# A change to a kernel

A Trainium2 kernel in raw Bass. Each change is traced through the code before it is run; then its result is given, and at the end why.

## The inputs

From the reference program:

~~~python
kernel_name = 'mk_lm_tower_d1_tok_ids2048_r4_551424'
~~~

The reference program's inputs, by name, type and shape:

~~~text
x: int32 [4, 512]
L0_tok_W: float32 [32000, 512]
L0_tok_delta_values: float32 [32768]
L0_tok_token_indices: int32 [64]
L0_attn_norm_w: float32 [512]
L0_attn_in_proj_w: float32 [6448, 512]
L0_attn_conv_w: float32 [3072, 4]
L0_attn_conv_b: float32 [3072]
L0_attn_dt_bias: float32 [48]
L0_attn_A_log: float32 [48]
L0_attn_D_param: float32 [48]
L0_attn_inner_norm_w: float32 [3072]
L0_attn_out_proj_w: float32 [512, 3072]
L0_attn_conv_state: float32 [1, 3072, 3]
L0_attn_ssm_state: float32 [1, 48, 128, 64]
L0_ffn_w1: float32 [2048, 512]
L0_ffn_g1: float32 [512]
L0_ffn_w2: float32 [2048, 512]
L0_ffn_g2: float32 [512]
L0_ffn_w3: float32 [512, 2048]
L0_ffn_g3: float32 [2048]
~~~

## The kernel

This version passes the check below. Parts that the changes do not touch are left out, as marked.

~~~python
from contextlib import ExitStack
import numpy as np
import concourse.bass as bass
from concourse import mybir
F32 = mybir.dt.float32
F32R = mybir.dt.float32r
BF16 = mybir.dt.bfloat16
I32 = mybir.dt.int32
ALU = mybir.AluOpType
ACT = mybir.ActivationFunctionType
AX = mybir.AxisListType
P = 128
VOCAB, DIM, TRAINED = 32000, 512, 64
BATCH, SEQ = 4, 512
TOKENS = BATCH * SEQ
TILES = TOKENS // P
KT = DIM // P
HEADS, HEAD, STATE, TAPS = 48, 64, 128, 4
INNER = HEADS * HEAD
GH = 4
GC = GH * HEAD
GROUPS = HEADS // GH
GT = GC // P
CHUNKS = SEQ // P
SLOTS = BATCH * CHUNKS
HIDDEN = 2048
HT = HIDDEN // P
EPS_NORM, EPS_RMS, EPS_BIT = 1e-5, 1e-5, 1e-8
MAGIC = 12582912.0
ATANH_HALF = 0.5493061443340549
RSQRT_GUESS = 1597463007.0
WCOLS = 2048
def newton_rsqrt(eng, sem, count, y, v, t, steps=3):
    def link(ins):
        nonlocal count
        count += 1
        ins.then_inc(sem, 1)
        eng.wait_ge(sem, count)
    link(eng.tensor_scalar(t.bitcast(I32), v.bitcast(I32), 1, None, ALU.logical_shift_right))
    link(eng.tensor_scalar(y.bitcast(I32), t.bitcast(I32), -1.0, RSQRT_GUESS, ALU.mult, ALU.add))
    for _ in range(steps):
        link(eng.tensor_tensor(t, y, y, ALU.mult))
        link(eng.scalar_tensor_tensor(out=t, in0=t, scalar=-0.5, in1=v, op0=ALU.mult, op1=ALU.mult))
        link(eng.scalar_tensor_tensor(out=y, in0=t, scalar=1.5, in1=y, op0=ALU.add, op1=ALU.mult))
    return count
def embed(nc, d, k):
    with ExitStack() as ctx:
        def sb(name, shape, dt=F32):
            return ctx.enter_context(nc.sbuf_tensor(name, shape, dt))
        def sem(name):
            return ctx.enter_context(nc.semaphore(name))
# ... lines 52 to 67 left out
        resid = sb("resid", [P, 2, DIM])
        xs = sb("xs", [P, 2, DIM])
        w_raw = sb("w_raw", [P, 2, WCOLS])
        p_delta = [ctx.enter_context(nc.psum_tensor(f"p_delta{i}", [P, DIM], F32)) for i in range(2)]
        p_xt = [ctx.enter_context(nc.psum_tensor(f"p_xt{i}", [P, KT, P], F32)) for i in range(2)]
        loaded, ids_ready, chain = sem("em_loaded"), sem("em_ids"), sem("em_chain")
# ... lines 74 to 80 left out
        n_w = 3 * HIDDEN * DIM // P // WCOLS
        block = ctx.enter_context(nc.Block())
        @block.sync
        def _(sp):
            sp.dma_start(id_col[:, :], d["id_col"]).then_inc(loaded, 16)
            sp.dma_start(tok[:, :], d["tok"]).then_inc(loaded, 16)
            sp.dma_start(id_row[:, :], d["id_row"].partition_broadcast(TRAINED)).then_inc(loaded, 16)
            sp.dma_start(delta[:, :], d["delta"]).then_inc(loaded, 16)
            sp.dma_start(norm_row[:, :], d["norm_w"].partition_broadcast(P)).then_inc(loaded, 16)
            sp.dma_start(k["ident"][:, :], d["ident"]).then_inc(loaded, 16)
            for n in range(n_w):
                if n >= 2:
                    sp.wait_ge(w_summed, n - 1)
                sp.dma_start(w_raw[:, n % 2, :], d["w_ffn"][n]).then_inc(w_loaded[n % 2], 16)
            for t in range(TILES):
                sp.wait_ge(resid_ready, t + 1)
                sp.dma_start(d["resid"][t], resid[:, t % 2, :]).then_inc(resid_stored[t % 2], 16)
            for i in range(2):
                sp.wait_ge(resid_stored[i], 16 * TILES // 2)
        @block.gpsimd
        def _(pool):
            pool.wait_ge(ids_ready, 1)
            for t in range(TILES):
                pool.indirect_dma_start(out=h0[:, t, :], out_offset=None, in_=d["W"],
                                        in_offset=bass.IndirectOffsetOnAxis(ap=row_id[:, t:t + 1], axis=0)
                                        ).then_inc(gathered, 16)
            for t in range(TILES):
                pool.wait_ge(x1_ready, t + 1)
                if t >= 2:
                    pool.wait_ge(resid_stored[t % 2], 16 * (t // 2))
                pool.tensor_tensor(resid[:, t % 2, :], h0[:, t, :], x1[:, t % 2, :], ALU.add
                                   ).then_inc(resid_ready, 1)
        @block.scalar
        def _(act):
            for n in range(n_w):
                act.wait_ge(w_loaded[n % 2], 16 * (n // 2 + 1))
                act.activation(w_raw[:, n % 2, :], w_raw[:, n % 2, :], ACT.Abs,
                               accum_out=k["w_sum"][:, n:n + 1]).then_inc(w_summed, 1)
            for t in range(TILES):
                act.wait_ge(xt_done, t + 1)
                act.activation(k["x_hi"][:, :, t * P:(t + 1) * P], p_xt[t % 2][:, :, :], ACT.Identity
                               ).then_inc(hi_done, 1)
        @block.tensor
        def _(pe):
            pe.wait_ge(hit_ready, 1)
            for t in range(TILES):
                if t >= 2:
                    pe.wait_ge(added, t - 1)
                pe.matmul(p_delta[t % 2][:, :], hit[:, t * P:(t + 1) * P], delta[:, :],
                          start=True, stop=True).then_inc(delta_done, 1)
            for t in range(TILES):
                pe.wait_ge(xs_ready, t + 1)
                if t >= 2:
                    pe.wait_ge(lo_done, t - 1)
                for j in range(KT):
                    last = pe.transpose(p_xt[t % 2][:, j, :], xs[:, t % 2, j * P:(j + 1) * P],
                                        k["ident"][:, :])
                last.then_inc(xt_done, 1)
# ... lines 139 to 141 left out
            def link(ins):
                nonlocal n
                n += 1
                ins.then_inc(chain, 1)
                dve.wait_ge(chain, n)
# ... lines 147 to 188 left out
def decays(nc, d, k):
    with ExitStack() as ctx:
        def sb(name, shape, dt=F32):
            return ctx.enter_context(nc.sbuf_tensor(name, shape, dt))
        def sem(name):
            return ctx.enter_context(nc.semaphore(name))
        TC = TILES * HEADS
# ... lines 196 to 208 left out
        a_log = sb("a_log", [HEADS, 1])
        neg_a = sb("neg_a", [HEADS, 1])
        neg_mask_f = sb("neg_mask_f", [P, P])
        rows_f = soft[0:10, 0:2 * GH * P].rearrange("r (n c) -> r n c", n=2)
        cols_f = soft[0:10, 2 * GH * P:2 * GH * P + 2 * P].rearrange("r (n c) -> r n c", n=2)
        p_proj = [ctx.enter_context(nc.psum_tensor(f"p_bcd{i}", [P, SEQ], F32)) for i in range(2)]
        p_cb = ctx.enter_context(nc.psum_tensor("p_cb", [P, 4, P], F32))
        p_bt = ctx.enter_context(nc.psum_tensor("p_bt", [P, 4, P], F32))
        p_ct = [ctx.enter_context(nc.psum_tensor(f"p_ct{i}", [P, 512], F32)) for i in range(2)]
        p_cq = [ctx.enter_context(nc.psum_tensor(f"p_cq{i}", [P, 512], F32)) for i in range(2)]
        HC = TC // 2
        loaded, w_hi_done, w_lo_done = sem("bd_loaded"), sem("bd_whi"), sem("bd_wlo")
# ... lines 221 to 223 left out
        cum_ready, hi_ready, lo_ready, stored = sem("bd_cum"), sem("bd_hi"), sem("bd_lo"), sem("bd_stored")
        ct_done, tok_ready, cq_done, diff_ready = sem("bd_ct"), sem("bd_tok"), sem("bd_cq"), sem("bd_diff")
        keep_in, zeroed = sem("bd_keep"), sem("bd_zero")
        block = ctx.enter_context(nc.Block())
        @block.sync
        def _(sp):
            for to, of in ((w_raw[:, :, :], d["w_bcd"]), (dt_bias[:, :], d["dt_bias"]), (a_log[:, :], d["a_log"]),
                           (tri[:, :], d["tri"]),
                           (pick_last[:, :], d["pick_last"]), (neg_mask_f[:, :], d["neg_mask"]),
                           (rows_f, d["rows"]), (cols_f, d["cols"]),
                           (k["d_row"][:, :], d["D"].partition_broadcast(P)),
                           (k["params"][:, :, :], d["params"])):
                sp.dma_start(to, of).then_inc(loaded, 16)
            sp.wait_ge(steps_v, 1)
            sp.dma_start(dt_pre[:, :], d["keep"].partition_broadcast(HEADS)).then_inc(keep_in, 16)
            sp.wait_ge(hi_ready, 1)
            sp.dma_start(d["cum"][0], cum_hi[:, :].bitcast(F32)).then_inc(stored, 16)
            sp.wait_ge(lo_ready, 1)
            sp.dma_start(d["cum"][1], cum_lo[:, :].bitcast(F32)).then_inc(stored, 16)
            sp.wait_ge(stored, 32)
        @block.gpsimd
        def _(pool):
            pool.memset(k["acc"][:, :, :], 0.0).then_inc(zeroed, 1)
        @block.tensor
        def _(pe):
            pe.wait_ge(w_lo_done, 1)
            for n in range(3 * BATCH):
                b, j = n // 3, n % 3
                if n >= 2:
                    m = n - 2
# ... lines 254 to 288 left out
            last.then_inc(cq_done, 1)
        @block.scalar
        def _(act):
            act.wait_ge(loaded, 10 * 16)
            act.activation(w_hi[:, :, :], w_raw[:, :, :], ACT.Identity).then_inc(w_hi_done, 1)
            act.activation(neg_a[:, :], a_log[:, :], ACT.Exp).then_inc(steps_a, 1)
            for b in range(BATCH):
                at = slice(b * SEQ, (b + 1) * SEQ)
                act.wait_ge(proj_done, 3 * b + 1)
                act.activation(b_t[:, at], p_proj[(3 * b) % 2][:, :], ACT.Identity).then_inc(evicted_a, 1)
                act.wait_ge(proj_done, 3 * b + 3)
                act.activation(dt_pre[:, at], p_proj[(3 * b + 2) % 2][0:HEADS, :], ACT.Identity,
                               bias=dt_bias[:, 0:1]).then_inc(evicted_a, 1)
            act.wait_ge(evicted_a, 2 * BATCH)
            act.wait_ge(consts, 4)
            act.activation(soft[:, :], dt_pre[:, :], ACT.Abs).then_inc(steps_a, 1)
            act.wait_ge(steps_a, 2)
            act.activation(soft[:, :], soft[:, :], ACT.Exp, scale=-1.0).then_inc(steps_a, 1)
            act.wait_ge(steps_a, 3)
            act.activation(soft[:, :], soft[:, :], ACT.Ln, bias=1.0).then_inc(steps_a, 1)
            for b in range(BATCH):
                act.wait_ge(bt_done, b + 1)
                act.activation(k["b_tok"][:, b * CHUNKS:(b + 1) * CHUNKS, :], p_bt[:, :, :], ACT.Identity
                               ).then_inc(bt_copied, 1)
            act.wait_ge(cum_ready, 1)
            act.activation(cum_hi[:, :], cum[:, :], ACT.Identity).then_inc(hi_ready, 1)
            act.wait_ge(tok_ready, 2)
            act.activation(k["e_cum"][:, :], cum_tok[:, :], ACT.Exp)
            act.wait_ge(cq_done, 1)
            for h in range(2):
                act.activation(k["e_all"][:, h * HC:(h + 1) * HC], p_cq[h][:, 0:HC], ACT.Exp).then_inc(steps_a, 1)
            act.wait_ge(diff_ready, 2)
            act.activation(k["e_rest"][:, :], k["e_rest"][:, :], ACT.Exp)
        @block.vector
        def _(dve):
            dve.wait_ge(loaded, 10 * 16)
            dve.wait_ge(w_hi_done, 1)
            dve.tensor_tensor(w_lo[:, :, :], w_raw[:, :, :], w_hi[:, :, :], ALU.subtract).then_inc(w_lo_done, 1)
            dve.tensor_copy(k["ident_b"][:, :], k["ident"][:, :]).then_inc(consts, 1)
            dve.tensor_copy(k["neg_mask"][:, :], neg_mask_f[:, :]).then_inc(consts, 1)
            dve.tensor_copy(k["rows"][:, :, :], rows_f).then_inc(consts, 1)
            dve.tensor_copy(k["cols"][:, :, :], cols_f).then_inc(consts, 1)
            for b in range(BATCH):
                dve.wait_ge(proj_done, 3 * b + 2)
                dve.tensor_copy(k["c_t"][:, b * SEQ:(b + 1) * SEQ], p_proj[(3 * b + 1) % 2][:, :]
                                ).then_inc(evicted_v, 1)
            dve.wait_ge(evicted_a, 2 * BATCH)
            dve.wait_ge(steps_a, 4)
            dve.scalar_tensor_tensor(out=soft[:, :], in0=dt_pre[:, :], scalar=0.0, in1=soft[:, :],
                                     op0=ALU.max, op1=ALU.add).then_inc(steps_v, 1)
            dve.wait_ge(steps_v, 1)
            dve.tensor_scalar(soft[:, :], soft[:, :], neg_a[:, 0:1], -1.0, ALU.mult, ALU.mult).then_inc(steps_v, 1)
            dve.wait_ge(steps_v, 2)
            dve.wait_ge(keep_in, 16)
            dve.tensor_tensor_scan(cum[:, :], dt_pre[:, :], soft[:, :], 0.0, ALU.mult, ALU.add).then_inc(cum_ready, 1)
            for b in range(BATCH):
                dve.wait_ge(cb_done, b + 1)
                dve.tensor_tensor(k["cb"][:, b * CHUNKS:(b + 1) * CHUNKS, :], p_cb[:, :, :],
                                  tri[:, :].unsqueeze(1).to_broadcast([P, CHUNKS, P]), ALU.mult
                                  ).then_inc(cb_masked, 1)
            dve.wait_ge(hi_ready, 1)
            dve.tensor_tensor(cum_lo[:, :], cum[:, :], cum_hi[:, :], ALU.subtract).then_inc(lo_ready, 1)
            dve.wait_ge(ct_done, 1)
            for h in range(2):
                dve.tensor_copy(cum_tok[:, h * HC:(h + 1) * HC], p_ct[h][:, 0:HC]).then_inc(tok_ready, 1)
            dve.wait_ge(tok_ready, 2)
            dve.wait_ge(steps_a, 6)
            for h in range(2):
                dve.tensor_tensor(k["e_rest"][:, h * HC:(h + 1) * HC], p_cq[h][:, 0:HC],
                                  cum_tok[:, h * HC:(h + 1) * HC], ALU.subtract).then_inc(diff_ready, 1)
def count(per_group, g, local):
    return g * per_group + local
def mixer(nc, d, k):
    with ExitStack() as ctx:
        def sb(name, shape, dt=F32):
            return ctx.enter_context(nc.sbuf_tensor(name, shape, dt))
        def sem(name):
            return ctx.enter_context(nc.semaphore("mx_" + name))
# ... lines 367 to 390 left out
        def bank(name, shape):
            return ctx.enter_context(nc.psum_tensor(name, shape, F32))
# ... lines 393 to 398 left out
        p_o = bank("p_o", [P, DIM])
        raw_in = [sem(f"raw_in{i}") for i in range(2)]
# ... lines 401 to 406 left out
        raw_done, tap_done = sem("raw"), sem("tap")
# ... lines 408 to 416 left out
        def wait(eng, s, per_group, g, local, unit=1):
            v = count(per_group, g, local)
            if isinstance(v, int) and v <= 0:
                return
            eng.wait_ge(s, v * unit)
        def exists(g, slot):
            return not isinstance(g, int) or 0 <= g * SLOTS + slot < GROUPS * SLOTS
# ... lines 424 to 431 left out
        def kind(s):
            return (s + 4) // 4, s % 4, s % 4 < GT
        def x_count(i, j):
            return GT * i + j + 1
        def state_count(i, q):
            return (CHUNKS - 1) * i + min(q + 1, CHUNKS - 1)
        block = ctx.enter_context(nc.Block())
        @block.sync
        def _(sp):
            def load_weights(g, n, src):
                wait(sp, w_lo_done, 6, g, 4 + n - 2 + 1)
                sp.dma_start(stage[:, n % 2, :], src).then_inc(raw_in[n % 2], 16)
            def load_rows(g, s):
                wait(sp, d_done, 16, g, s - 1)
                at = slice((s % SLOTS) * P, (s % SLOTS + 1) * P)
                gg = g + s // SLOTS
                heads = bass.ds(gg * GH, GH)
                sp.dma_start(k["rows"][0:2, s % 2, :].bitcast(F32).rearrange("r (h t) -> r h t", h=GH),
                             d["cum"][:, heads, at]).then_inc(rows_in[s % 2], 16)
                for part in range(2):
                    sp.dma_start(k["cols"][2 + part * GH:2 + (part + 1) * GH, s % 2, :].bitcast(F32),
                                 d["cum"][part, heads, at]).then_inc(rows_in[s % 2], 16)
            def body(g, s):
                if s == -4:
                    for n in range(2, 6):
                        load_weights(-1, n, d["w_in"][0, n - 2])
                    sp.dma_start(h_first[:, :, :], d["h_first"][0]).then_inc(h_in, 16)
                    for n in range(2):
                        load_rows(0, n)
                if s == 0:
                    for n in range(2):
                        load_weights(g, n, d["w_out"][g, n])
                if 0 <= s and exists(g, s + 2):
                    load_rows(g, s + 2)
                if s in (4, 5, 8, 9) and exists(g, SLOTS):
                    j = (4, 5, 8, 9).index(s)
                    load_weights(g, j + 2, d["w_in"][g + 1, j])
                if s == 14 and exists(g, SLOTS):
                    wait(sp, y_mm, 16, g, 13)
                    wait(sp, hdec_done, 12, g, 10)
                    sp.dma_start(h_first[:, :, :], d["h_first"][g + 1]).then_inc(h_in, 16)
            groups(sp, body)
# ... lines 474 to 635 left out
            def parameters(g):
                dve.tensor_scalar(half[:, :], k["params"][:, bass.ds(g, 1), 0:12], 0.5, None, ALU.mult
                                  ).then_inc(par_done, 1)
                dve.tensor_copy(pad[:, :, 0:TAPS - 1], k["params"][:, bass.ds(g, 1), 12:18]
                                .rearrange("p g (j t) -> p (g j) t", j=GT)).then_inc(par_done, 1)
# ... lines 641 to 644 left out
            def per_head(e, t, g):
                return e[:, bass.ds(g * GH + t * HEADS, GH)].unsqueeze(2).to_broadcast([P, GH, HEAD])
# ... lines 647 to 734 left out
        def _(pool):
            def per_head(e):
                return e.unsqueeze(2).to_broadcast([P, GH, HEAD])
            def body(g, s):
                if not exists(g, s) or s < 0:
                    return
                i, q, t = s // CHUNKS, s % CHUNKS, s % SLOTS
                wait(pool, xtok_done, 8, g, x_count(i, GT - 1))
                wait(pool, yx_done, 16, g, s)
                if s == 0:
                    wait(pool, tables_done, 2, g, 2)
                pool.tensor_tensor(xd[:, :, :], x_tok[:, i % 2, q, :].rearrange("p (h c) -> p h c", h=GH),
                                   per_head(d_now[:, :]), ALU.mult).then_inc(xd_done, 1)
                if q < CHUNKS - 1:
                    if q == 0:
                        state = h_first
                        if i == 0:
                            wait(pool, h_in, 1, g, 1, 16)
                    else:
                        state = h_next
                    wait(pool, h_done, 12, g, state_count(i, q) - 1)
                    pool.tensor_tensor(h_dec[:, :, :], state[:, :, :],
                                       per_head(all_now[:, t, :]), ALU.mult).then_inc(hdec_done, 1)
                wait(pool, ys_done, 16, g, s + 1)
                wait(pool, xd_done, 16, g, s + 1)
                yv = y[:, s % 2, :].rearrange("p (h c) -> p h c", h=GH)
                pool.tensor_tensor(yv, yv, xd[:, :, :], ALU.add).then_inc(yx_done, 1)
            groups(pool, body)
def ffn(nc, d, k):
    with ExitStack() as ctx:
        def sb(name, shape, dt=F32):
            return ctx.enter_context(nc.sbuf_tensor(name, shape, dt))
        def sem(name):
            return ctx.enter_context(nc.semaphore("ff_" + name))
        h1 = k["acc"]
        n_w = 3 * HIDDEN * DIM // P // WCOLS
        per_w = n_w // 3
        NQ = HIDDEN // DIM
        HH = HT // 2
        tern = sb("tern", [P, 3, KT * HIDDEN], BF16)
        raw = sb("ff_raw", [P, 2, WCOLS])
        below = sb("below", [P, WCOLS], BF16)
        resid = sb("ff_resid", [P, 2, DIM])
        ones = sb("ones", [P, P])
        g12 = sb("g12", [P, 2, DIM])
        g3 = sb("g3", [P, HIDDEN])
        stats = sb("ff_stats", [P, TILES, 6])
        mv = sb("ff_mv", [P, TILES, 2])
        names = ("ff_r", "ff_tmp", "ff_v", "ff_rstd", "ff_ms", "ff_rb", "ff_rn", "ff_minus")
        r, tmp, v, rstd, ms, rb, rn, minus_mean = (sb(n, [P, TILES]) for n in names)
        s3, pos, neg, den, ath = (sb(n, [P, 3]) for n in ("s3", "pos", "neg", "den", "ath"))
        sum3 = sb("sum3", [P, 3])
        u12 = sb("u12", [P, 2, DIM])
        size12, top12, scale12 = (sb(n, [P, 2]) for n in ("size12", "top12", "scale12"))
        deq12 = sb("deq12", [P, 2, 2])
# ... lines 790 to 793 left out
        u3 = sb("u3", [P, 2, HIDDEN])
# ... lines 795 to 798 left out
        q3 = sb("q3", [P, HIDDEN], BF16)
        q3_t = sb("q3_t", [P, HT, P], BF16)
        res = sb("res", [P, 2, DIM])
        def bank(name, shape, dt=F32):
            return ctx.enter_context(nc.psum_tensor(name, shape, dt))
# ... lines 804 to 807 left out
        p_o = bank("p_out", [P, DIM])
        loaded, first = sem("loaded"), sem("first")
        resid_in = [sem(f"resid{i}") for i in range(2)]
        raw_in = [sem(f"raw{i}") for i in range(2)]
        h1_done, sums_ready, mean_done, ln_in, ln_done = sem("h1"), sem("sums"), sem("mean"), sem("lnin"), sem("ln")
        below_done, tern_done = sem("below"), sem("tern")
        prep_step, u12_done, deq_done = sem("prep_step"), sem("u12"), sem("deq")
        q12_done, qt_done, qtc_done = sem("q12"), sem("qt"), sem("qtc")
        w12_done, sw_done, h_done = sem("w12"), sem("sw"), sem("h")
        hss_done, u3_ready = sem("hss"), sem("u3r")
        hid_step, u3_done, q3_done = sem("hid_step"), sem("u3"), sem("q3")
        deq3_done = sem("deq3")
        ht_done, htc_done, o_done, res_done = sem("ht"), sem("htc"), sem("o"), sem("res")
        out_done = [sem(f"out{i}") for i in range(2)]
        PREP_STEPS, HIDDEN_STEPS = 6, 16
        def wait(eng, s, per_tile, t, local=0, unit=1):
            g, k_th = t
            value = (2 * per_tile * unit) * g + (per_tile * k_th + local) * unit
            if isinstance(value, int) and value <= 0:
                return
            eng.wait_ge(s, value)
        def tile(t, off):
            return t[0], t[1] + off
        def exists(t):
            return not isinstance(t[0], int) or 0 <= 2 * t[0] + t[1] < TILES
        def number(t):
            return 2 * t[0] + t[1]
        def slots(eng, body):
            for t in range(6):
                body((0, t))
            with eng.Fori(3, TILES // 2 - 1) as g:
                for t in range(2):
                    body((g, t))
            for t in range(TILES - 2, TILES + 3):
                body((0, t))
        block = ctx.enter_context(nc.Block())
        @block.sync
        def _(sp):
            for n in range(2):
                sp.dma_start(resid[:, n % 2, :], d["resid"][n]).then_inc(resid_in[n % 2], 16)
            for n in range(2):
                sp.dma_start(raw[:, n % 2, :], d["w_ffn"][n]).then_inc(raw_in[n % 2], 16)
            sp.dma_start(ones[:, :], d["ones"]).then_inc(loaded, 16)
            for n in range(2):
                sp.dma_start(g12[:, n, :], d["g12"][n].partition_broadcast(P)).then_inc(loaded, 16)
            sp.dma_start(g3[:, :], d["g3"].partition_broadcast(P)).then_inc(loaded, 16)
            for n in range(2, TILES):
                sp.wait_ge(h1_done, n - 1)
                sp.dma_start(resid[:, n % 2, :], d["resid"][n]).then_inc(resid_in[n % 2], 16)
            for n in range(2, n_w):
                sp.wait_ge(tern_done, n - 1)
                sp.dma_start(raw[:, n % 2, :], d["w_ffn"][n]).then_inc(raw_in[n % 2], 16)
            def body(t):
                u = tile(t, -3)
                if exists(u):
                    wait(sp, res_done, 1, u, 1)
                    sp.dma_start(d["out"][bass.ds(number(u) * P, P), :], res[:, u[1] % 2, :]
                                 ).then_inc(out_done[u[1] % 2], 16)
            slots(sp, body)
            for i in range(2):
                sp.wait_ge(out_done[i], 16 * TILES // 2)
        @block.tensor
        def _(pe):
            pe.wait_ge(loaded, 4 * 16)
            pe.wait_ge(sums_ready, 1)
            pe.matmul(p_o[:, 0:3], ones[:, :], sum3[:, :], start=True, stop=True).then_inc(mean_done, 1)
            def turn_inputs(t):
                wait(pe, q12_done, 2, t, 2)
                wait(pe, qtc_done, 1, t)
                for w in range(2):
                    for c in range(KT):
                        last = pe.transpose(p_q[:, w * KT + c, :], q12[:, w, c * P:(c + 1) * P], k["ident_b"][:, :])
                last.then_inc(qt_done, 1)
# ... lines 881 to 902 left out
                                     start=(c == 0), stop=(c == HT - 1))
                last.then_inc(o_done, 1)
            turn_inputs((0, 0))
            pe.wait_ge(ln_in, 1)
            pe.wait_ge(tern_done, 2 * per_w)
            def body(t):
                back = tile(t, -2)
                if isinstance(t[0], int) and t[1] == 2:
                    pe.wait_ge(tern_done, n_w)
                for n in range(NQ):
                    if exists(t):
                        up(t, n)
                    if n < 2 and exists(back):
                        turn_hidden(back, n)
                    if n == 2 and exists(tile(t, 1)):
                        turn_inputs(tile(t, 1))
                if exists(back):
                    down(back)
            slots(pe, body)
        @block.scalar
        def _(act):
            act.wait_ge(ln_in, 1)
            act.activation(ath[:, :], den[:, :], ACT.Ln).then_inc(ln_done, 1)
            def quantised_inputs(t):
                for w in range(2):
                    wait(act, u12_done, 2, t, w + 1)
                    wait(act, qt_done, 1, t)
                    act.activation(q12[:, w, :], u12[:, w, :], ACT.Copy, bias=-MAGIC).then_inc(q12_done, 1)
            def copy_inputs(t):
                wait(act, qt_done, 1, t, 1)
                wait(act, w12_done, NQ, tile(t, -1))
                act.activation(q_t[:, t[1] % 2, :, :], p_q[:, :, :], ACT.Copy).then_inc(qtc_done, 1)
            def copy_hidden(t, half):
                wait(act, ht_done, 2, t, half + 1)
                wait(act, o_done, 1, t)
                act.activation(q3_t[:, half * HH:(half + 1) * HH, :], p_h[half][:, :, :], ACT.Copy
                               ).then_inc(htc_done, 1)
            quantised_inputs((0, 0))
            copy_inputs((0, 0))
            quantised_inputs((0, 1))
            def body(t):
                back = tile(t, -2)
                for n in range(NQ):
                    if exists(t):
                        wait(act, w12_done, NQ, t, n + 1)
                        wait(act, deq_done, 1, t, 1)
                        wait(act, h_done, NQ, t, n - 1)
                        act.activation(sw[:, n % 2, :], p1[n % 2][:, :], ACT.Silu,
                                       scale=deq12[:, t[1] % 2, 0:1]).then_inc(sw_done, 1)
                    if n < 2 and exists(back):
                        copy_hidden(back, n)
                    if n == 2 and exists(tile(t, 1)):
                        copy_inputs(tile(t, 1))
                u = tile(t, -1)
                if exists(u):
                    wait(act, u3_done, 1, u, 1)
                    wait(act, ht_done, 2, u)
                    act.activation(q3[:, :], u3[:, u[1] % 2, :], ACT.Copy, bias=-MAGIC).then_inc(q3_done, 1)
                if exists(t):
                    wait(act, h_done, NQ, t, NQ)
                    wait(act, hss_done, 1, t)
                    act.activation(hsq[:, :], h[:, t[1] % 2, :], ACT.Square,
                                   accum_out=hss[:, t[1] % 2:t[1] % 2 + 1]).then_inc(hss_done, 1)
                if exists(tile(t, 2)):
                    quantised_inputs(tile(t, 2))
            slots(act, body)
        @block.gpsimd
        def _(pool):
            pool.wait_ge(loaded, 4 * 16)
            def body(t):
                if not exists(t):
                    return
                for n in range(NQ):
                    at = slice(n * DIM, (n + 1) * DIM)
                    wait(pool, h_done, NQ, t, n + 1)
                    wait(pool, q3_done, 1, t, -1)
                    pool.tensor_tensor(u3[:, t[1] % 2, at], h[:, t[1] % 2, at], g3[:, at], ALU.mult
                                       ).then_inc(u3_ready, 1)
            slots(pool, body)
        @block.vector
        def _(dve):
            n_first = 0
            def link(ins):
                nonlocal n_first
                n_first += 1
                ins.then_inc(first, 1)
                dve.wait_ge(first, n_first)
            link(dve.tensor_reduce(v[:, :], k["y_sq"][:, :].rearrange("p (t g) -> p t g", g=GROUPS), AX.X, ALU.add))
            link(dve.tensor_scalar(v[:, :], v[:, :], 1.0 / INNER, EPS_RMS, ALU.mult, ALU.add))
            n_first = newton_rsqrt(dve, first, n_first, r[:, :], v[:, :], tmp[:, :])
            dve.tensor_reduce(sum3[:, :], k["w_sum"][:, :].rearrange("p (w c) -> p w c", w=3), AX.X, ALU.add
                              ).then_inc(sums_ready, 1)
            dve.wait_ge(mean_done, 1)
            link(dve.tensor_scalar(s3[:, :], p_o[:, 0:3], 1.0 / (HIDDEN * DIM), None, ALU.mult))
            link(dve.tensor_scalar(pos[:, :], s3[:, :], EPS_BIT, ATANH_HALF, ALU.add, ALU.mult))
            link(dve.tensor_scalar(neg[:, :], pos[:, :], -1.0, None, ALU.mult))
            link(dve.tensor_scalar(den[:, :], s3[:, :], -1.0, 1.0, ALU.mult, ALU.add))
            link(dve.reciprocal(den[:, :], den[:, :]))
            dve.scalar_tensor_tensor(out=den[:, :], in0=s3[:, :], scalar=1.0, in1=den[:, :],
                                     op0=ALU.add, op1=ALU.mult).then_inc(ln_in, 1)
            def ternary(i):
                w = i // per_w
                dve.wait_ge(raw_in[i % 2], 16 * (i // 2 + 1))
                if i:
                    dve.wait_ge(tern_done, i)
                dve.tensor_scalar(below[:, :], raw[:, i % 2, :], neg[:, w:w + 1], None, ALU.is_lt
                                  ).then_inc(below_done, 1)
                dve.wait_ge(below_done, i + 1)
                dve.scalar_tensor_tensor(out=tern[:, w, (i % per_w) * WCOLS:(i % per_w + 1) * WCOLS],
                                         in0=raw[:, i % 2, :], scalar=pos[:, w:w + 1], in1=below[:, :],
                                         op0=ALU.is_gt, op1=ALU.subtract).then_inc(tern_done, 1)
            for t in range(TILES):
                dve.wait_ge(resid_in[t % 2], 16 * (t // 2 + 1))
                dve.scalar_tensor_tensor(out=h1[:, t, :], in0=h1[:, t, :], scalar=r[:, t:t + 1],
                                         in1=resid[:, t % 2, :], op0=ALU.mult, op1=ALU.add).then_inc(h1_done, 1)
                if t:
                    dve.wait_ge(h1_done, t)
                    dve.bn_stats(stats[:, t - 1, :], h1[:, t - 1, :]).then_inc(first, 1)
                    n_first += 1
                if t in (6, 12):
                    ternary(t // 6 - 1)
            dve.wait_ge(h1_done, TILES)
            link(dve.bn_stats(stats[:, TILES - 1, :], h1[:, TILES - 1, :]))
            for t in range(TILES):
# ... lines 1027 to 1029 left out
            link(dve.tensor_scalar(v[:, :], mv[:, :, 1], EPS_NORM, None, ALU.add))
            dve.tensor_scalar(minus_mean[:, :], mv[:, :, 0], -1.0, None, ALU.mult).then_inc(first, 1)
            n_first += 1
            n_first = newton_rsqrt(dve, first, n_first, rstd[:, :], v[:, :], tmp[:, :])
            link(dve.tensor_tensor(ms[:, :], rstd[:, :], rstd[:, :], ALU.mult))
            link(dve.tensor_tensor(ms[:, :], ms[:, :], mv[:, :, 1], ALU.mult))
            link(dve.tensor_scalar(ms[:, :], ms[:, :], EPS_BIT, None, ALU.add))
            n_first = newton_rsqrt(dve, first, n_first, rb[:, :], ms[:, :], tmp[:, :])
            link(dve.tensor_tensor(rn[:, :], rb[:, :], rstd[:, :], ALU.mult))
            dve.wait_ge(ln_done, 1)
            link(dve.tensor_scalar(ath[:, :], ath[:, :], 0.5 / 127.0, None, ALU.mult))
            dve.wait_ge(loaded, 4 * 16)
            def prepare(t, step):
                def after(n):
                    wait(dve, prep_step, PREP_STEPS, t, n)
                def col(a):
                    return a[:, bass.ds(number(t), 1)]
# ... lines 1047 to 1075 left out
            def h1_of(t):
                return h1[:, bass.ds(number(t), 1), :].rearrange("p a c -> p (a c)")
# ... lines 1078 to 1130 left out
                    dve.wait_ge(out_done[k_th % 2], 16 * g + 16 * (k_th // 2))
                dve.scalar_tensor_tensor(out=res[:, t[1] % 2, :], in0=p_o[:, :], scalar=deq3[:, t[1] % 2:t[1] % 2 + 1],
                                         in1=h1_of(t), op0=ALU.mult, op1=ALU.add).then_inc(res_done, 1)
            for i in range(2, per_w):
                ternary(i)
            for step in range(9):
                prepare((0, 0), step)
            for i in range(per_w, 2 * per_w):
                ternary(i)
            for step in range(9):
                prepare((0, 1), step)
            def body(t):
                u, ahead = tile(t, -1), tile(t, 2)
                def hidden_steps(*steps):
                    if exists(u):
                        for step in steps:
                            hidden(u, step)
                def prepare_steps(*steps):
                    if exists(ahead):
                        for step in steps:
                            prepare(ahead, step)
                if exists(tile(t, -3)):
                    result(tile(t, -3))
                hidden_steps(0)
                for n in range(NQ):
                    hidden_steps(3 * n + 1)
                    if exists(t):
                        product(t, n)
                    hidden_steps(3 * n + 2)
                    prepare_steps(n)
                    hidden_steps(3 * n + 3)
                    if isinstance(t[0], int) and t[1] < 2:
                        for i in range(2 * per_w + 2 * t[1], 2 * per_w + 2 * t[1] + 2):
                            if n == i % 2:
                                ternary(i)
                hidden_steps(13)
                prepare_steps(4)
                hidden_steps(14)
                prepare_steps(5)
                hidden_steps(15)
                prepare_steps(6)
                hidden_steps(16, 17)
                prepare_steps(7, 8)
            slots(dve, body)
def build(nc, d):
    d = dict(d)
    d["resid"] = nc.dram_tensor("resid_scratch", [TILES, P, DIM], F32, kind="Internal").ap()
    d["cum"] = nc.dram_tensor("cum_scratch", [2, HEADS, TOKENS], F32, kind="Internal").ap()
    with ExitStack() as ctx:
        def sb(name, shape, dt=F32):
            return ctx.enter_context(nc.sbuf_tensor(name, shape, dt))
        TC = TILES * HEADS
        k = {
            "acc": sb("acc", [P, TILES, DIM]),
            "w_sum": sb("w_sum", [P, 12]),
            "y_sq": sb("y_sq", [P, TILES * GROUPS]),
            "ident": sb("ident_f", [P, P]),
            "ident_b": sb("ident_b", [P, P], BF16),
        }
        with ExitStack() as inner:
            def sbi(name, shape, dt=F32):
                return inner.enter_context(nc.sbuf_tensor(name, shape, dt))
# ... lines 1193 to 1226 left out
    params = np.concatenate([per_channel.reshape(GROUPS, GT, P, 6).transpose(2, 0, 1, 3).reshape(P, GROUPS, 12),
                             np.asarray(L0_attn_conv_state)[0].reshape(GROUPS, GT, P, 3).transpose(2, 0, 1, 3)
                             .reshape(P, GROUPS, 6)], 2)
# ... lines 1230 to 1262 left out
def kernel(**inputs):
# ... lines 1264 to 1267 left out
    for name, a in layouts(**inputs).items():
        a = np.ascontiguousarray(a)
        arrays[f"in_{name}"] = a
        d[name] = nc.dram_tensor(f"in_{name}", a.shape, mybir.dt.from_np(a.dtype), kind="ExternalInput").ap()
    d["out"] = nc.dram_tensor("out_dram", [TOKENS, DIM], F32, kind="ExternalOutput").ap()
# ... lines 1273 to 1276 left out
~~~

## The check

Each version is built for the chip and then run in the instruction-level simulator with its race detector on. The run must end, and the outputs must be finite and agree with the reference within bounds. A version can fail by a data race, a semaphore race, a deadlock, NaN or inf, wrong values, a read of memory that it has not written, or a refusal by the build. The simulator fills memory that was never written with NaN and refuses most reads of bytes that still belong to an earlier tile.

## Change 1, to the kernel above

~~~diff
--- before.py
+++ after.py
@@ -27,7 +27,6 @@
 HT = HIDDEN // P
 EPS_NORM, EPS_RMS, EPS_BIT = 1e-5, 1e-5, 1e-8
 MAGIC = 12582912.0
-ATANH_HALF = 0.5493061443340549
 RSQRT_GUESS = 1597463007.0
 WCOLS = 2048
 def newton_rsqrt(eng, sem, count, y, v, t, steps=3):
@@ -209,6 +208,8 @@
         a_log = sb("a_log", [HEADS, 1])
         neg_a = sb("neg_a", [HEADS, 1])
         neg_mask_f = sb("neg_mask_f", [P, P])
+        ones = k["c_t"][:, 0:P]
+        sum3, s3, den = (sb(n, [P, 3]) for n in ("sum3", "s3", "den"))
         rows_f = soft[0:10, 0:2 * GH * P].rearrange("r (n c) -> r n c", n=2)
         cols_f = soft[0:10, 2 * GH * P:2 * GH * P + 2 * P].rearrange("r (n c) -> r n c", n=2)
         p_proj = [ctx.enter_context(nc.psum_tensor(f"p_bcd{i}", [P, SEQ], F32)) for i in range(2)]
@@ -224,6 +225,7 @@
         cum_ready, hi_ready, lo_ready, stored = sem("bd_cum"), sem("bd_hi"), sem("bd_lo"), sem("bd_stored")
         ct_done, tok_ready, cq_done, diff_ready = sem("bd_ct"), sem("bd_tok"), sem("bd_cq"), sem("bd_diff")
         keep_in, zeroed = sem("bd_keep"), sem("bd_zero")
+        sizes, mean_done, ln_in, ln_done = sem("bd_sizes"), sem("bd_mean"), sem("bd_lnin"), sem("bd_ln")
         block = ctx.enter_context(nc.Block())
         @block.sync
         def _(sp):
@@ -232,7 +234,7 @@
                            (pick_last[:, :], d["pick_last"]), (neg_mask_f[:, :], d["neg_mask"]),
                            (rows_f, d["rows"]), (cols_f, d["cols"]),
                            (k["d_row"][:, :], d["D"].partition_broadcast(P)),
-                           (k["params"][:, :, :], d["params"])):
+                           (k["params"][:, :, :], d["params"]), (ones, d["ones"])):
                 sp.dma_start(to, of).then_inc(loaded, 16)
             sp.wait_ge(steps_v, 1)
             sp.dma_start(dt_pre[:, :], d["keep"].partition_broadcast(HEADS)).then_inc(keep_in, 16)
@@ -247,6 +249,8 @@
         @block.tensor
         def _(pe):
             pe.wait_ge(w_lo_done, 1)
+            pe.wait_ge(sizes, 1)
+            pe.matmul(p_cq[0][:, 0:3], ones, sum3[:, :], start=True, stop=True).then_inc(mean_done, 1)
             for n in range(3 * BATCH):
                 b, j = n // 3, n % 3
                 if n >= 2:
@@ -289,7 +293,7 @@
             last.then_inc(cq_done, 1)
         @block.scalar
         def _(act):
-            act.wait_ge(loaded, 10 * 16)
+            act.wait_ge(loaded, 11 * 16)
             act.activation(w_hi[:, :, :], w_raw[:, :, :], ACT.Identity).then_inc(w_hi_done, 1)
             act.activation(neg_a[:, :], a_log[:, :], ACT.Exp).then_inc(steps_a, 1)
             for b in range(BATCH):
@@ -306,6 +310,8 @@
             act.activation(soft[:, :], soft[:, :], ACT.Exp, scale=-1.0).then_inc(steps_a, 1)
             act.wait_ge(steps_a, 3)
             act.activation(soft[:, :], soft[:, :], ACT.Ln, bias=1.0).then_inc(steps_a, 1)
+            act.wait_ge(ln_in, 1)
+            act.activation(k["ath"][:, :], den[:, :], ACT.Ln).then_inc(ln_done, 1)
             for b in range(BATCH):
                 act.wait_ge(bt_done, b + 1)
                 act.activation(k["b_tok"][:, b * CHUNKS:(b + 1) * CHUNKS, :], p_bt[:, :, :], ACT.Identity
@@ -321,13 +327,26 @@
             act.activation(k["e_rest"][:, :], k["e_rest"][:, :], ACT.Exp)
         @block.vector
         def _(dve):
-            dve.wait_ge(loaded, 10 * 16)
+            dve.wait_ge(loaded, 11 * 16)
             dve.wait_ge(w_hi_done, 1)
             dve.tensor_tensor(w_lo[:, :, :], w_raw[:, :, :], w_hi[:, :, :], ALU.subtract).then_inc(w_lo_done, 1)
             dve.tensor_copy(k["ident_b"][:, :], k["ident"][:, :]).then_inc(consts, 1)
             dve.tensor_copy(k["neg_mask"][:, :], neg_mask_f[:, :]).then_inc(consts, 1)
             dve.tensor_copy(k["rows"][:, :, :], rows_f).then_inc(consts, 1)
             dve.tensor_copy(k["cols"][:, :, :], cols_f).then_inc(consts, 1)
+            dve.tensor_reduce(sum3[:, :], k["w_sum"][:, :].rearrange("p (w c) -> p w c", w=3), AX.X, ALU.add
+                              ).then_inc(sizes, 1)
+            dve.wait_ge(mean_done, 1)
+            dve.tensor_scalar(s3[:, :], p_cq[0][:, 0:3], 1.0 / (HIDDEN * DIM), None, ALU.mult).then_inc(sizes, 1)
+            dve.wait_ge(sizes, 2)
+            dve.tensor_scalar(k["inv3"][:, :], s3[:, :], EPS_BIT, None, ALU.add).then_inc(sizes, 1)
+            dve.tensor_scalar(den[:, :], s3[:, :], -1.0, 1.0, ALU.mult, ALU.add).then_inc(sizes, 1)
+            dve.wait_ge(sizes, 4)
+            dve.reciprocal(k["inv3"][:, :], k["inv3"][:, :])
+            dve.reciprocal(den[:, :], den[:, :]).then_inc(sizes, 1)
+            dve.wait_ge(sizes, 5)
+            dve.scalar_tensor_tensor(out=den[:, :], in0=s3[:, :], scalar=1.0, in1=den[:, :],
+                                     op0=ALU.add, op1=ALU.mult).then_inc(ln_in, 1)
             for b in range(BATCH):
                 dve.wait_ge(proj_done, 3 * b + 2)
                 dve.tensor_copy(k["c_t"][:, b * SEQ:(b + 1) * SEQ], p_proj[(3 * b + 1) % 2][:, :]
@@ -346,6 +365,8 @@
                 dve.tensor_tensor(k["cb"][:, b * CHUNKS:(b + 1) * CHUNKS, :], p_cb[:, :, :],
                                   tri[:, :].unsqueeze(1).to_broadcast([P, CHUNKS, P]), ALU.mult
                                   ).then_inc(cb_masked, 1)
+            dve.wait_ge(ln_done, 1)
+            dve.tensor_scalar(k["ath"][:, :], k["ath"][:, :], 0.5 / 127.0, None, ALU.mult)
             dve.wait_ge(hi_ready, 1)
             dve.tensor_tensor(cum_lo[:, :], cum[:, :], cum_hi[:, :], ALU.subtract).then_inc(lo_ready, 1)
             dve.wait_ge(ct_done, 1)
@@ -773,17 +794,14 @@
         HH = HT // 2
         tern = sb("tern", [P, 3, KT * HIDDEN], BF16)
         raw = sb("ff_raw", [P, 2, WCOLS])
-        below = sb("below", [P, WCOLS], BF16)
         resid = sb("ff_resid", [P, 2, DIM])
-        ones = sb("ones", [P, P])
         g12 = sb("g12", [P, 2, DIM])
         g3 = sb("g3", [P, HIDDEN])
         stats = sb("ff_stats", [P, TILES, 6])
         mv = sb("ff_mv", [P, TILES, 2])
         names = ("ff_r", "ff_tmp", "ff_v", "ff_rstd", "ff_ms", "ff_rb", "ff_rn", "ff_minus")
         r, tmp, v, rstd, ms, rb, rn, minus_mean = (sb(n, [P, TILES]) for n in names)
-        s3, pos, neg, den, ath = (sb(n, [P, 3]) for n in ("s3", "pos", "neg", "den", "ath"))
-        sum3 = sb("sum3", [P, 3])
+        ath = k["ath"]
         u12 = sb("u12", [P, 2, DIM])
         size12, top12, scale12 = (sb(n, [P, 2]) for n in ("size12", "top12", "scale12"))
         deq12 = sb("deq12", [P, 2, 2])
@@ -809,8 +827,7 @@
         loaded, first = sem("loaded"), sem("first")
         resid_in = [sem(f"resid{i}") for i in range(2)]
         raw_in = [sem(f"raw{i}") for i in range(2)]
-        h1_done, sums_ready, mean_done, ln_in, ln_done = sem("h1"), sem("sums"), sem("mean"), sem("lnin"), sem("ln")
-        below_done, tern_done = sem("below"), sem("tern")
+        h1_done, tanh_done, tern_done = sem("h1"), sem("tanh"), sem("tern")
         prep_step, u12_done, deq_done = sem("prep_step"), sem("u12"), sem("deq")
         q12_done, qt_done, qtc_done = sem("q12"), sem("qt"), sem("qtc")
         w12_done, sw_done, h_done = sem("w12"), sem("sw"), sem("h")
@@ -847,16 +864,19 @@
                 sp.dma_start(resid[:, n % 2, :], d["resid"][n]).then_inc(resid_in[n % 2], 16)
             for n in range(2):
                 sp.dma_start(raw[:, n % 2, :], d["w_ffn"][n]).then_inc(raw_in[n % 2], 16)
-            sp.dma_start(ones[:, :], d["ones"]).then_inc(loaded, 16)
             for n in range(2):
                 sp.dma_start(g12[:, n, :], d["g12"][n].partition_broadcast(P)).then_inc(loaded, 16)
             sp.dma_start(g3[:, :], d["g3"].partition_broadcast(P)).then_inc(loaded, 16)
+            def chunk(n):
+                sp.wait_ge(tern_done, n - 1)
+                sp.dma_start(raw[:, n % 2, :], d["w_ffn"][n]).then_inc(raw_in[n % 2], 16)
             for n in range(2, TILES):
                 sp.wait_ge(h1_done, n - 1)
                 sp.dma_start(resid[:, n % 2, :], d["resid"][n]).then_inc(resid_in[n % 2], 16)
-            for n in range(2, n_w):
-                sp.wait_ge(tern_done, n - 1)
-                sp.dma_start(raw[:, n % 2, :], d["w_ffn"][n]).then_inc(raw_in[n % 2], 16)
+                if n % 2:
+                    chunk(n // 2 + 1)
+            for n in range(TILES // 2 + 1, n_w):
+                chunk(n)
             def body(t):
                 u = tile(t, -3)
                 if exists(u):
@@ -868,9 +888,6 @@
                 sp.wait_ge(out_done[i], 16 * TILES // 2)
         @block.tensor
         def _(pe):
-            pe.wait_ge(loaded, 4 * 16)
-            pe.wait_ge(sums_ready, 1)
-            pe.matmul(p_o[:, 0:3], ones[:, :], sum3[:, :], start=True, stop=True).then_inc(mean_done, 1)
             def turn_inputs(t):
                 wait(pe, q12_done, 2, t, 2)
                 wait(pe, qtc_done, 1, t)
@@ -903,7 +920,6 @@
                                      start=(c == 0), stop=(c == HT - 1))
                 last.then_inc(o_done, 1)
             turn_inputs((0, 0))
-            pe.wait_ge(ln_in, 1)
             pe.wait_ge(tern_done, 2 * per_w)
             def body(t):
                 back = tile(t, -2)
@@ -921,8 +937,10 @@
             slots(pe, body)
         @block.scalar
         def _(act):
-            act.wait_ge(ln_in, 1)
-            act.activation(ath[:, :], den[:, :], ACT.Ln).then_inc(ln_done, 1)
+            def squashed(i):
+                act.wait_ge(raw_in[i % 2], 16 * (i // 2 + 1))
+                act.activation(raw[:, i % 2, :], raw[:, i % 2, :], ACT.Tanh,
+                               scale=k["inv3"][:, i // per_w:i // per_w + 1]).then_inc(tanh_done, 1)
             def quantised_inputs(t):
                 for w in range(2):
                     wait(act, u12_done, 2, t, w + 1)
@@ -937,6 +955,8 @@
                 wait(act, o_done, 1, t)
                 act.activation(q3_t[:, half * HH:(half + 1) * HH, :], p_h[half][:, :, :], ACT.Copy
                                ).then_inc(htc_done, 1)
+            for i in range(2 * per_w):
+                squashed(i)
             quantised_inputs((0, 0))
             copy_inputs((0, 0))
             quantised_inputs((0, 1))
@@ -954,21 +974,24 @@
                     if n == 2 and exists(tile(t, 1)):
                         copy_inputs(tile(t, 1))
                 u = tile(t, -1)
-                if exists(u):
-                    wait(act, u3_done, 1, u, 1)
-                    wait(act, ht_done, 2, u)
-                    act.activation(q3[:, :], u3[:, u[1] % 2, :], ACT.Copy, bias=-MAGIC).then_inc(q3_done, 1)
                 if exists(t):
                     wait(act, h_done, NQ, t, NQ)
                     wait(act, hss_done, 1, t)
                     act.activation(hsq[:, :], h[:, t[1] % 2, :], ACT.Square,
                                    accum_out=hss[:, t[1] % 2:t[1] % 2 + 1]).then_inc(hss_done, 1)
+                if exists(u):
+                    wait(act, u3_done, 1, u, 1)
+                    wait(act, ht_done, 2, u)
+                    act.activation(q3[:, :], u3[:, u[1] % 2, :], ACT.Copy, bias=-MAGIC).then_inc(q3_done, 1)
                 if exists(tile(t, 2)):
                     quantised_inputs(tile(t, 2))
+                if isinstance(t[0], int) and t[1] < 2:
+                    for i in range(2):
+                        squashed(2 * per_w + 2 * t[1] + i)
             slots(act, body)
         @block.gpsimd
         def _(pool):
-            pool.wait_ge(loaded, 4 * 16)
+            pool.wait_ge(loaded, 3 * 16)
             def body(t):
                 if not exists(t):
                     return
@@ -990,27 +1013,11 @@
             link(dve.tensor_reduce(v[:, :], k["y_sq"][:, :].rearrange("p (t g) -> p t g", g=GROUPS), AX.X, ALU.add))
             link(dve.tensor_scalar(v[:, :], v[:, :], 1.0 / INNER, EPS_RMS, ALU.mult, ALU.add))
             n_first = newton_rsqrt(dve, first, n_first, r[:, :], v[:, :], tmp[:, :])
-            dve.tensor_reduce(sum3[:, :], k["w_sum"][:, :].rearrange("p (w c) -> p w c", w=3), AX.X, ALU.add
-                              ).then_inc(sums_ready, 1)
-            dve.wait_ge(mean_done, 1)
-            link(dve.tensor_scalar(s3[:, :], p_o[:, 0:3], 1.0 / (HIDDEN * DIM), None, ALU.mult))
-            link(dve.tensor_scalar(pos[:, :], s3[:, :], EPS_BIT, ATANH_HALF, ALU.add, ALU.mult))
-            link(dve.tensor_scalar(neg[:, :], pos[:, :], -1.0, None, ALU.mult))
-            link(dve.tensor_scalar(den[:, :], s3[:, :], -1.0, 1.0, ALU.mult, ALU.add))
-            link(dve.reciprocal(den[:, :], den[:, :]))
-            dve.scalar_tensor_tensor(out=den[:, :], in0=s3[:, :], scalar=1.0, in1=den[:, :],
-                                     op0=ALU.add, op1=ALU.mult).then_inc(ln_in, 1)
             def ternary(i):
                 w = i // per_w
-                dve.wait_ge(raw_in[i % 2], 16 * (i // 2 + 1))
-                if i:
-                    dve.wait_ge(tern_done, i)
-                dve.tensor_scalar(below[:, :], raw[:, i % 2, :], neg[:, w:w + 1], None, ALU.is_lt
-                                  ).then_inc(below_done, 1)
-                dve.wait_ge(below_done, i + 1)
-                dve.scalar_tensor_tensor(out=tern[:, w, (i % per_w) * WCOLS:(i % per_w + 1) * WCOLS],
-                                         in0=raw[:, i % 2, :], scalar=pos[:, w:w + 1], in1=below[:, :],
-                                         op0=ALU.is_gt, op1=ALU.subtract).then_inc(tern_done, 1)
+                dve.wait_ge(tanh_done, i + 1)
+                dve.tensor_scalar(tern[:, w, (i % per_w) * WCOLS:(i % per_w + 1) * WCOLS], raw[:, i % 2, :],
+                                  MAGIC, -MAGIC, ALU.add, ALU.add).then_inc(tern_done, 1)
             for t in range(TILES):
                 dve.wait_ge(resid_in[t % 2], 16 * (t // 2 + 1))
                 dve.scalar_tensor_tensor(out=h1[:, t, :], in0=h1[:, t, :], scalar=r[:, t:t + 1],
@@ -1019,8 +1026,8 @@
                     dve.wait_ge(h1_done, t)
                     dve.bn_stats(stats[:, t - 1, :], h1[:, t - 1, :]).then_inc(first, 1)
                     n_first += 1
-                if t in (6, 12):
-                    ternary(t // 6 - 1)
+                if t % 2:
+                    ternary(t // 2)
             dve.wait_ge(h1_done, TILES)
             link(dve.bn_stats(stats[:, TILES - 1, :], h1[:, TILES - 1, :]))
             for t in range(TILES):
@@ -1036,9 +1043,7 @@
             link(dve.tensor_scalar(ms[:, :], ms[:, :], EPS_BIT, None, ALU.add))
             n_first = newton_rsqrt(dve, first, n_first, rb[:, :], ms[:, :], tmp[:, :])
             link(dve.tensor_tensor(rn[:, :], rb[:, :], rstd[:, :], ALU.mult))
-            dve.wait_ge(ln_done, 1)
-            link(dve.tensor_scalar(ath[:, :], ath[:, :], 0.5 / 127.0, None, ALU.mult))
-            dve.wait_ge(loaded, 4 * 16)
+            dve.wait_ge(loaded, 3 * 16)
             def prepare(t, step):
                 def after(n):
                     wait(dve, prep_step, PREP_STEPS, t, n)
@@ -1131,14 +1136,9 @@
                     dve.wait_ge(out_done[k_th % 2], 16 * g + 16 * (k_th // 2))
                 dve.scalar_tensor_tensor(out=res[:, t[1] % 2, :], in0=p_o[:, :], scalar=deq3[:, t[1] % 2:t[1] % 2 + 1],
                                          in1=h1_of(t), op0=ALU.mult, op1=ALU.add).then_inc(res_done, 1)
-            for i in range(2, per_w):
-                ternary(i)
-            for step in range(9):
-                prepare((0, 0), step)
-            for i in range(per_w, 2 * per_w):
-                ternary(i)
-            for step in range(9):
-                prepare((0, 1), step)
+            for t in range(2):
+                for step in range(9):
+                    prepare((0, t), step)
             def body(t):
                 u, ahead = tile(t, -1), tile(t, 2)
                 def hidden_steps(*steps):
@@ -1159,10 +1159,6 @@
                     hidden_steps(3 * n + 2)
                     prepare_steps(n)
                     hidden_steps(3 * n + 3)
-                    if isinstance(t[0], int) and t[1] < 2:
-                        for i in range(2 * per_w + 2 * t[1], 2 * per_w + 2 * t[1] + 2):
-                            if n == i % 2:
-                                ternary(i)
                 hidden_steps(13)
                 prepare_steps(4)
                 hidden_steps(14)
@@ -1171,6 +1167,9 @@
                 prepare_steps(6)
                 hidden_steps(16, 17)
                 prepare_steps(7, 8)
+                if isinstance(t[0], int) and t[1] < 2:
+                    for i in range(2):
+                        ternary(2 * per_w + 2 * t[1] + i)
             slots(dve, body)
 def build(nc, d):
     d = dict(d)
@@ -1183,6 +1182,8 @@
         k = {
             "acc": sb("acc", [P, TILES, DIM]),
             "w_sum": sb("w_sum", [P, 12]),
+            "inv3": sb("inv3", [P, 3]),
+            "ath": sb("ath", [P, 3]),
             "y_sq": sb("y_sq", [P, TILES * GROUPS]),
             "ident": sb("ident_f", [P, P]),
             "ident_b": sb("ident_b", [P, P], BF16),
~~~

### Trace

1. Diff inventory, in order.
   - `ATANH_HALF` goes.
   - `decays` gains `ones = k["c_t"][:, 0:P]`, `sum3`, `s3`, `den` and four semaphores. It also gains an eleventh `loaded` DMA, a PE matmul into `p_cq[0][:, 0:3]`, an ACT `Ln` into `k["ath"]`, a DVE chain on `sizes`, and a DVE scale of `ath`.
   - `ffn` loses `below`, `ones` and the scale chain.
   - SP interleaves `chunk(n)` with the residual loads.
   - PE loses its first matmul and the `loaded` and `ln_in` waits.
   - ACT gains `squashed(i)` on `raw`, `tanh_done`, and Square before the `q3` copy.
   - Pool and DVE wait for 48 on `loaded`.
   - `ternary` becomes one `tensor_scalar`, called at odd `t` and at the end of bodies 0 and 1.
   - `k` gains `inv3` and `ath`.

2. The `loaded` count in `decays`. The list holds w_raw, dt_bias, a_log, tri, pick_last, neg_mask, rows, cols, d_row and params, which is 10; `ones` makes 11. Both ACT and DVE wait for `11 * 16`. In `ffn`, two g12 loads and one g3 give 3 × 16 = 48, which Pool and DVE wait for. Both totals agree.

3. Are the bytes of `ones` there before the matmul, and safe until it ends? PE waits `sizes >= 1`. DVE increments it after its own wait for all 176 of `loaded`, so the DMA has landed. The first `k["c_t"]` copy comes after `dve.wait_ge(mean_done, 1)`, so the matmul has finished reading. That order is closed.
   The dtype of `c_t` is declared in lines left out. The Trainium skill says in its DMA page that a float32r destination always casts and that casting needs the GpSimd queue. So this load from SP is legal only if `c_t` is plain fp32. The code writes `.bitcast(F32)` where `k["rows"]` and `cum_hi` take part in DMAs and omits it here, which fits fp32 but does not prove it. This stays a residual risk.

4. The `sizes` chain, by values. Reduce gives 1, with `w_sum` complete since the embed block. PE sets `mean_done` to 1. The product into `s3` gives 2 and is waited for. The add into `inv3` gives 3 and the `den` form gives 4. After the wait for 4, both reciprocals have finished inputs. The reciprocal of `den` gives 5, waited for before the last `den` step raises `ln_in`. The reciprocal of `inv3` has no increment; could a reader overtake it? Its only reader is ACT in the `ffn` block, with the ends of the `decays` and mixer blocks between. All increments of `sizes` come from DVE in program order, so each threshold has one meaning.

5. PSUM bank of `p_cq[0]`. PE writes three columns and DVE reads them after `mean_done`. The later PE writes of `p_cq` sit in left-out lines, but their results feed `cq_done`. DVE's read precedes every proj eviction by DVE on its queue, and PE waits for such evictions before it can finish the projections. A new group there cannot meet that read.

6. Could `decays` lock up? DVE reaches `sizes` after `w_lo_done`, which needs only ACT's `w_hi_done`. PE reaches the matmul after `w_lo_done`. No projection is awaited by DVE before `mean_done`. ACT's wait for `ln_in` comes after softplus, long after DVE raised it. ACT writes `ath`, and DVE scales it after `ln_done`; `steps_a` keeps its counts 1 to 6. No cycle exists.

7. SP's interleaving in `ffn`. n = 3 gives chunk 2, 5 gives 3, 13 gives 7, 15 gives 8; then `range(9, 12)` gives 9, 10 and 11. With chunks 0 and 1 preloaded, all 12 appear once.
   - First trip: at n = 3 SP needs `h1_done` 2 and then `tern_done` 1. DVE at t = 1 supplies h1 and runs `ternary(0)` on preloaded data.
   - Middle trip: n = 9 loads chunk 5 after `tern_done` 4, from `ternary(3)` at t = 7. Residual 9 needs `h1_done` 8, also t = 7.
   - Late trip: `ternary(7)` at t = 15 needs chunk 7, issued at n = 13 after `tern_done` 6 at t = 11.
   SP never awaits something DVE does behind an unissued load.

8. Slot reuse of `raw`. Chunk n overwrites slot n % 2 after `tern_done >= n - 1`, which is `ternary(n - 2)`. That DVE read waited for `tanh_done >= n - 1`, so ACT's in-place write is also over. `squashed(i)` waits `16 * (i // 2 + 1)`, on a per-slot semaphore whose next load cannot start before. Removing `below_done` removes its buffer with it, so no reader is left uncovered.

9. Do ternaries 8 to 11 hang against PE? PE waits for 8 before its body and 12 at tile 2. ACT ends body 0 with `quantised_inputs((0, 2))`, needing DVE's `prepare` of tile 2 in DVE body 0 and `turn_inputs(1)` in PE body 0. Both precede DVE's `ternary(8)`. Chunk 10 waits for `tern_done` 9 from `ternary(8)`, and chunk 11 for 10 from `ternary(9)`. ACT body 1 squashes 10 and 11 and DVE body 1 consumes them, while PE body 1 has no `back`. PE then passes 12. The condition `t[1] < 2` with an integer group matches only tiles 0 and 1, as the tail uses 14 upward.

10. Square moved before the `q3` copy. It formerly ran after `u3_done` of tile t - 1; does that removal expose `hss[t % 2]` to DVE's read for tile t - 2? Square waits for `h_done` of all four products of tile t. Those are issued in DVE body t, after `hidden(t - 2)` in body t - 1. The Trainium skill describes VectorE's queue as strict FIFO. The read itself lies in left-out `hidden`, whose step chain likely waits past it. For a cycle, `q3` of t - 1 would have to be needed by products of t; Pool needs only `q3` of t - 2. That direction is clear.

11. Values and operands. `inv3` is 1/(mean + eps). Rounding tanh(w·inv3) by adding and subtracting MAGIC gives ±1 beyond 0.5, the same point as the old `ATANH_HALF` threshold. A tie rounds to 0, as `is_gt` gave. The values −1, 0 and 1 are exact in bf16. A `[P, 1]` scale for ACT is legal, and `inv3` has a column per weight. Tanh error could flip only weights beside the threshold.

12. Removed PE waits. `ident_b` comes from an earlier block, `p_o` loses its three-column reader, and `tern_done` still guards weights. `ath` is final before the block. SBUF shrinks in `ffn` and grows by a few words elsewhere.

13. Forecast: the riskiest new access is the reuse of `c_t` as `ones`, closed in time by `mean_done` before the first `c_t` copy; its unseen dtype is the main doubt. The moved Square is second, behind `h_done`. No printed line leads to a fault, so a pass is expected.

Verdict before the run: it passes the check (chance of passing: 79 in 100).

### Result

The version passed the check.

## Why change 1 passed

A near version deadlocked:

~~~text
DeadlockException: Deadlock detected!
simulate(): machine quiescent with 48 timeline(s) still parked — deadlock:
  core 0 I-6966: parked on SemWait { wait: SyncWait { sync_type: semaphore, id: 191, ant_name: Some("ff_tern"), wait_mode: sem_ge_imm, wait_value: Some(3), wait_reg: None }, receive_overhead_ns: 0 }
  core 0 I-7055: parked on SemWait { wait: SyncWait { sync_type: semaphore, id: 195, ant_name: Some("ff_q12"), wait_mode: sem_ge_imm, wait_value: Some(2), wait_reg: None }, receive_overhead_ns: 29 }
[cut]
~~~

From that version to this one:

~~~diff
--- before.py
+++ after.py
@@ -868,11 +868,14 @@
                 sp.dma_start(g12[:, n, :], d["g12"][n].partition_broadcast(P)).then_inc(loaded, 16)
             sp.dma_start(g3[:, :], d["g3"].partition_broadcast(P)).then_inc(loaded, 16)
-            for n in range(2, max(TILES, n_w)):
-                if n < TILES:
-                    sp.wait_ge(h1_done, n - 1)
-                    sp.dma_start(resid[:, n % 2, :], d["resid"][n]).then_inc(resid_in[n % 2], 16)
-                if n < n_w:
-                    sp.wait_ge(tern_done, n - 1)
-                    sp.dma_start(raw[:, n % 2, :], d["w_ffn"][n]).then_inc(raw_in[n % 2], 16)
+            def chunk(n):
+                sp.wait_ge(tern_done, n - 1)
+                sp.dma_start(raw[:, n % 2, :], d["w_ffn"][n]).then_inc(raw_in[n % 2], 16)
+            for n in range(2, TILES):
+                sp.wait_ge(h1_done, n - 1)
+                sp.dma_start(resid[:, n % 2, :], d["resid"][n]).then_inc(resid_in[n % 2], 16)
+                if n % 2:
+                    chunk(n // 2 + 1)
+            for n in range(TILES // 2 + 1, n_w):
+                chunk(n)
             def body(t):
                 u = tile(t, -3)
~~~

The easiest place to break was SP's one queue, which loads both the residual tiles and the weight chunks. DVE calls `ternary(t // 2)` at odd `t`, after it has waited for residual `t`. So `tern_done` advances by one per two residual tiles.

The near version loaded chunk n in the same trip as residual n. At n = 4 it issued residual 4, then waited for `tern_done` 3. That count comes from `ternary(2)` at t = 5, which needs residual 5, still behind the wait on SP. The message shows exactly `ff_tern` with `wait_value: Some(3)`. The parked `ff_q12` wait for 2 is likely PE's `turn_inputs((0, 0))`, a consequence.

Here `if n % 2:` with `chunk(n // 2 + 1)` halves the pace. At odd n SP waits for `tern_done` n // 2, which comes from `ternary(n // 2 - 1)` at t = n - 2, while residual n is already issued. At n = 7, chunk 4 waits for 3, raised at t = 5. At n = 15, chunk 8 waits for 7, raised at t = 13. Chunks 9 to 11 follow once every residual is issued. The deciding rule comes from the code: an in-order queue must not wait for work that needs a load behind that wait. The message confirms it.

The trace in hindsight. Step 7 decided it: it ran the interleaving and asked whether SP waits for DVE work behind an unissued load, which is the near version's fault. Its counts hold when recomputed.

Step 9 is false in "ACT ends body 0 with `quantised_inputs((0, 2))`": body 0 ends with `squashed(8)` and `squashed(9)`, and the quantising comes just before them. Its conclusion stands.

Step 3 left the dtype of `c_t` open; the pass shows that the `ones` load was accepted. Step 5 rested partly on left-out PE waits and step 10 on left-out `hidden`; the pass found no fault there in the simulator. A chip run of either version: not run.

To carry over. When two load streams are interleaved on one issuing queue, match each wait to the consumer's own pace: work out which consumer trip raises the awaited count, and check that every load that trip needs was issued before the wait.
